# A change to a kernel

A Trainium2 kernel in Tile. Each change is traced through the code before it is run; then its result is given, and at the end why.

## The inputs

From the reference program:

~~~python
kernel_name = 'mk_adj_resnorm_d2_adj_128_c4e846'
def setup_inputs(seed: int = 0):
    np.random.seed(seed)
    _w = jnp.asarray
    def _rec_inputs():
        import jax
        import jax.numpy as jnp
        _gk = jax.random.key(seed)
        x = -0.0003929 + 0.9999 * jax.random.normal(jax.random.fold_in(_gk, 1), (16, 1024, 128), jnp.float32)
        _a = jax.random.bernoulli(jax.random.fold_in(_gk, 2), 0.015625, (1024, 1024))
        _a = jnp.logical_or(_a, jnp.swapaxes(_a, -1, -2))
        _a = jnp.logical_or(_a, jnp.eye(1024, dtype=bool))
        _af = _a.astype(jnp.float32)
        _af = _af * jax.random.uniform(jax.random.fold_in(_gk, 3), (1024, 1024), jnp.float32, 0.05, 0.00012207)
        adj = _af
        return x, adj
    x, adj = _rec_inputs()
    def _L0_gnn_setup():
        import jax, jax.numpy as jnp
        import numpy as np
        key = jax.random.key(seed)
        k1, k2, k3, k4 = jax.random.split(key, 4)
        B, N, F_in, F_out = (16, 8192, 128, 128)
        x = jax.random.normal(k1, (B, N, F_in), dtype=jnp.float32)
        adj = jax.random.uniform(k2, (N, N), dtype=jnp.float32) / N
        stdv = 1.0 / np.sqrt(F_in)
        weight = jax.random.uniform(k3, (F_in, F_out), dtype=jnp.float32, minval=-stdv, maxval=stdv)
        bias = jax.random.uniform(k4, (F_out,), dtype=jnp.float32, minval=-stdv, maxval=stdv)
        return {'x': x, 'adj': adj, 'weight': weight, 'bias': bias}
    _L0_gnn_all = _L0_gnn_setup()
    _L0_gnn_in = {k: v for k, v in _L0_gnn_all.items() if k in ('weight', 'bias', )}
    del _L0_gnn_all
    def _L1_gnn_setup():
        import jax, jax.numpy as jnp
        import numpy as np
        B, N, D = (32, 1024, 128)
        TIME_STEP = 5
        key = jax.random.key(seed)
        ks = jax.random.split(key, 12)
        s2 = 1.0 / np.sqrt(2 * D)
        s1 = 1.0 / np.sqrt(D)
        return {'input': jax.random.normal(ks[0], (B, N, D), jnp.float32), 'in_matrix': jax.random.uniform(ks[1], (N, N), jnp.float32), 'out_matrix': jax.random.uniform(ks[2], (N, N), jnp.float32), 'w3_w': jax.random.normal(ks[3], (D, 2 * D), jnp.float32) * s2, 'w3_b': jnp.zeros((D,), jnp.float32), 'u3_w': jax.random.normal(ks[4], (D, D), jnp.float32) * s1, 'u3_b': jnp.zeros((D,), jnp.float32), 'w4_w': jax.random.normal(ks[5], (D, 2 * D), jnp.float32) * s2, 'w4_b': jnp.zeros((D,), jnp.float32), 'w5_w': jax.random.normal(ks[6], (D, 2 * D), jnp.float32) * s2, 'w5_b': jnp.zeros((D,), jnp.float32), 'u5_w': jax.random.normal(ks[7], (D, D), jnp.float32) * s1, 'u5_b': jnp.zeros((D,), jnp.float32), 'time_step': TIME_STEP}
    _L1_gnn_all = _L1_gnn_setup()
    _L1_gnn_in = {k: v for k, v in _L1_gnn_all.items() if k in ('w3_w', 'w3_b', 'u3_w', 'u3_b', 'w4_w', 'w4_b', 'w5_w', 'w5_b', 'u5_w', 'u5_b', )}
    del _L1_gnn_all
    return {
        "x": x,
        "adj": adj,
        "L0_gnn_weight": _L0_gnn_in["weight"],
        "L0_gnn_bias": _L0_gnn_in["bias"],
        "L1_gnn_w3_w": _L1_gnn_in["w3_w"],
        "L1_gnn_w3_b": _L1_gnn_in["w3_b"],
        "L1_gnn_u3_w": _L1_gnn_in["u3_w"],
        "L1_gnn_u3_b": _L1_gnn_in["u3_b"],
        "L1_gnn_w4_w": _L1_gnn_in["w4_w"],
        "L1_gnn_w4_b": _L1_gnn_in["w4_b"],
        "L1_gnn_w5_w": _L1_gnn_in["w5_w"],
        "L1_gnn_w5_b": _L1_gnn_in["w5_b"],
        "L1_gnn_u5_w": _L1_gnn_in["u5_w"],
        "L1_gnn_u5_b": _L1_gnn_in["u5_b"],
    }
~~~

## The kernel

This version passes the check below. Parts that the changes do not touch are left out, as marked.

~~~python
from collections import deque
from contextlib import ExitStack, nullcontext
import concourse.bass as bass
import concourse.tile as tile
from concourse import mybir
from concourse.bass import ts
from concourse.masks import make_identity
from concourse._compat import with_exitstack
F32 = mybir.dt.float32
AF = mybir.ActivationFunctionType
ALU = mybir.AluOpType
EPS = 1e-5
STEPS = 5
QUAD = 4
@with_exitstack
def kernel_body(
    ctx: ExitStack,
    tc: tile.TileContext,
    x: bass.AP,
    adj: bass.AP,
    w0: bass.AP,
    b0: bass.AP,
# ... lines 23 to 33 left out
):
    nc = tc.nc
    B, N, D = x.shape
    P = 128
    C = N // P
    HALF = N // 2
    QT = N // 4
    SQ = 32
    CH = C // 2
    assert D == P and N == 1024 and B % QUAD == 0
    NQ = B // QUAD
    PSUM = bass.MemoryType.PSUM
    const = ctx.enter_context(tc.tile_pool(name="const", bufs=1))
    work = ctx.enter_context(tc.tile_pool(name="work", bufs=1))
    dram = ctx.enter_context(tc.tile_pool(name="dram", bufs=1, space=bass.MemoryType.DRAM))
    ps_m = ctx.enter_context(tc.tile_pool(name="ps_m", bufs=1, space=PSUM))
    rows = const.tile([P, QUAD, N], F32, name="rows")
    hid = const.tile([P, QUAD, N], F32, name="hid")
    agg = const.tile([P, QUAD, N], F32, name="agg")
    tsum = const.tile([P, 4, 2, HALF], F32, name="tsum")
    first = const.tile([P, 2, N], F32, name="first")
    hvs = const.tile([P, 2, HALF], F32, name="hvs")
    inner = [const.tile([P, 4, 2, QT], F32, name=f"inner{i}") for i in range(2)]
    ypad = [const.tile([P, N], F32, name=f"ypad{i}") for i in range(2)]
    z_of = [tsum[:, i].rearrange("p k x -> p (k x)") for i in (1, 0)]
    rh_of = [tsum[:, i].rearrange("p k x -> p (k x)") for i in (2, 3)]
    saved = dram.tile([B, P, N], F32, name="saved")
    turned = [dram.tile([16, P, 64], F32, name=f"turned{i}") for i in range(3)]
    closing = [dram.tile([16, P, 64], F32, name=f"closing{i}") for i in range(QUAD)]
    hidden = [dram.tile([16, P, 64], F32, name=f"hidden{i}") for i in range(QUAD)]
    seeded = [ps_m.tile([P, HALF], F32, name=f"seeded{i}") for i in range(2)]
    pb = ps_m.tile([P, HALF], F32, name="pb")
    turns = [0]
    def bank(name, i=None):
        if i is None:
            i = turns[0]
            turns[0] = (i + 1) % 3
        return ps_m.tile([P, HALF], F32, tag=f"g{i}", name=name)
    def as_rows(b, src):
        return src[b].rearrange("(p c) d -> p c d", c=C)
    def chunked(t):
        return t.rearrange("p (c d) -> p c d", c=C)
    def chunk_cols(t, c):
        return t.rearrange("p (n q c) -> p n c q", n=4, c=2)[:, c // 2, c % 2]
    def load(q, dst, src_of, ks=range(QUAD)):
        for k in ks:
            nc.sync.dma_start(dst[:, k], src_of(q * QUAD + k))
    def x_rows(b):
        return x[b].rearrange("(p c) d -> p (c d)", c=C)
    def saved_rows(b):
        return saved[b]
    queues = (nc.sync, nc.scalar)
# ... lines 86 to 94 left out
    power = const.tile([P, C], F32, name="power")
    nc.vector.memset(power, -0.5)
    warm = const.tile([P, 1], F32, name="warm")
    nc.scalar.copy(warm, power[:, :1])
    ident = const.tile([P, P], F32, name="ident")
    make_identity(nc, ident)
    blk = [const.tile([P, 2, CH, HALF], F32, name=f"a{i}") for i in range(2)]
    s1 = const.tile([P, CH, HALF], F32, name="s1")
    s2 = const.tile([P, CH, HALF], F32, name="s2")
    s4 = const.tile([P, CH, HALF], F32, name="s4")
    outer = {
        1: blk[0][:, 0], 2: blk[0][:, 1], 3: s4, 4: blk[1][:, 1], 5: s1, 6: s2, 7: blk[1][:, 0],
    }
    e12 = const.tile([P, 2, 4, 2, QT], F32, name="e12")
    extra = {n: const.tile([P, 3, 2, QT], F32, name=f"e{n}") for n in range(3, 8)}
    extra.update({1: e12[:, 0], 2: e12[:, 1]})
    def quarter(n, i, j):
        return outer[n][:, 2 * j : 2 * j + 2, ts(i, QT)]
    left = {}
    for n in outer:
        e = extra[n]
        left[n] = {
            1: quarter(n, 0, 0), 2: quarter(n, 0, 1), 3: e[:, 2], 4: quarter(n, 1, 1),
            5: e[:, 0], 6: e[:, 1], 7: e[:, 3] if n < 3 else quarter(n, 1, 0),
        }
    def left_sums(a11, a12, a21, a22, s1, s2, s3, s4, put=lambda op: op):
        put(nc.vector.tensor_add(s1, a21, a22))
        put(nc.vector.tensor_sub(s2, s1, a11))
        put(nc.vector.tensor_sub(s4, a12, s2))
        return put(nc.vector.tensor_sub(s3, a11, a21))
    def inner_left(n, *put):
        lt = left[n]
        left_sums(lt[1], lt[2], quarter(n, 1, 0), lt[4], lt[5], lt[6], lt[7], lt[3], *put)
    def inner_left_12():
        a = [[blk[0][:, :, 2 * j : 2 * j + 2, ts(i, QT)] for j in range(2)] for i in range(2)]
        return left_sums(*a[0], *a[1], e12[:, :, 0], e12[:, :, 1], e12[:, :, 3], e12[:, :, 2])
    def turn_adj(c):
        cols = raws[c].rearrange("p (q k) -> p k q", k=C)
        i, at = divmod(c, CH)
        for j in range(2):
            pt = bank(f"pt_adj_{c}_{j}")
            pt3 = pt.rearrange("p (k q) -> p k q", k=CH)
            for k in range(CH):
                op = nc.tensor.transpose(pt3[:, k, :], cols[:, j * CH + k, :], ident)
                if c < CH:
                    tc.keep_in_program_order(op)
            dst = blk[i][:, j, :, ts(at, P)]
            if j == 0 and i == 0:
                nc.vector.tensor_copy(dst, pt3)
            else:
                nc.scalar.copy(dst, pt3)
    for t in (pb, *seeded):
        for k in range(CH):
            nc.tensor.matmul(t[:, ts(k, P)], ident, ident, start=(k == 0), stop=True,
                             skip_group_check=True)
    for c in range(CH):
        turn_adj(c)
    last_left = inner_left_12()
    w0_sb = const.tile([P, D], F32, name="w0_sb")
    b0_bc = const.tile([P, D], F32, name="b0_bc")
    bias = const.tile([P, 8], F32, name="bias")
    bz = const.tile([P, 1], F32, name="bz")
    br = const.tile([P, 1], F32, name="br")
    bh = const.tile([P, 1], F32, name="bh")
    w_t = {n: const.tile([P, D], F32, name=f"{n}_t") for n in ("w3", "w4", "w5", "u3", "u5")}
    def layer0_weights():
        nc.sync.dma_start(w0_sb, w0)
        nc.sync.dma_start(b0_bc, bass.AP(tensor=b0.tensor, offset=b0.offset, ap=[[0, P], [1, D]]))
    raw_of = {
        "w3": (w3_w, hvs[:, 0, : 2 * D]), "w4": (w4_w, hvs[:, 0, 2 * D :]),
        "w5": (w5_w, hvs[:, 1, : 2 * D]), "u3": (u3_w, hvs[:, 1, 2 * D : 3 * D]),
        "u5": (u5_w, hvs[:, 1, 3 * D :]),
    }
    def load_layer1_weights():
        for j, v in enumerate((w3_b, w4_b, w5_b, u3_b, u5_b)):
            nc.sync.dma_start(bias[:, j : j + 1], v[:, None])
        for w, raw in raw_of.values():
            nc.sync.dma_start(raw, w)
    def layer1_weights():
        tc.keep_in_program_order(nc.vector.tensor_add(bz, bias[:, 0:1], bias[:, 3:4]))
        tc.keep_in_program_order(nc.vector.tensor_add(br, bias[:, 1:2], bias[:, 3:4]))
        tc.keep_in_program_order(nc.vector.tensor_add(bh, bias[:, 2:3], bias[:, 4:5]))
        for w, raw in raw_of.values():
            if w.shape[1] == 2 * D:
                tc.keep_in_program_order(
                    nc.vector.tensor_add(raw[:, :D], raw[:, :D], raw[:, D : 2 * D])
                )
    def turn_weights():
        for name, (_, raw) in raw_of.items():
            pt = bank(f"pt_{name}")
            tc.keep_in_program_order(nc.tensor.transpose(pt[:, :P], raw[:, :D], ident))
            nc.vector.tensor_copy(w_t[name], pt[:, :P])
    def layernorm(y, tag, store, now=False):
        n = y.shape[1]
        stats = work.tile([P, C, 6], F32, tag="stats", bufs=2, name=f"stats_{tag}")
        mv = work.tile([P, C, 2], F32, tag="mv", bufs=3, name=f"mv_{tag}")[:, :n]
        for c in range(n + 1):
            if c < n:
                pin(nc.vector.bn_stats(stats[:, c, :], y[:, c, :]))
            if c > 0:
                last_stats[0] = pin(nc.vector.bn_aggr(mv[:, c - 1, :], stats[:, c - 1, :]))
        rstd = work.tile([P, C], F32, tag="rstd", bufs=6, name=f"rstd_{tag}")[:, :n]
        shift = work.tile([P, C], F32, tag="shift", bufs=6, name=f"shift_{tag}")[:, :n]
        if now in (True, "DVE"):
            pin(nc.vector.tensor_scalar(rstd, mv[:, :, 1], EPS, None, ALU.add))
            pin(nc.vector.tensor_scalar(shift, mv[:, :, 0], -1.0, None, ALU.mult))
            nc.gpsimd.tensor_tensor(rstd, rstd, power[:, :n], ALU.pow)
            if now != "DVE":
                nc.gpsimd.tensor_tensor(shift, shift, rstd, ALU.mult)
        else:
            nc.gpsimd.tensor_scalar(rstd, mv[:, :, 1], EPS, None, ALU.add)
            nc.gpsimd.tensor_tensor(rstd, rstd, power[:, :n], ALU.pow)
            nc.gpsimd.tensor_tensor(shift, mv[:, :, 0], rstd, ALU.mult)
            nc.gpsimd.tensor_scalar(shift, shift, -1.0, None, ALU.mult)
        def apply(c):
            return nc.scalar.activation(
                y[:, c, :], y[:, c, :], AF.Identity,
                bias=shift[:, c : c + 1], scale=rstd[:, c : c + 1],
            )
        def put():
            nc.sync.dma_start(store, y)
        if now == "DVE":
            def step():
                for c in range(n):
                    pin(nc.vector.tensor_scalar(
                        y[:, c, :], y[:, c, :], shift[:, c : c + 1], rstd[:, c : c + 1],
                        ALU.add, ALU.mult,
                    ))
                put()
            return step
        elif now is True:
            for c in range(n):
                pin(apply(c))
            pin(nc.scalar.dma_start(store, y))
        else:
            for c in range(n):
                waiting.append((slot[0], lambda c=c: tc.keep_in_program_order(apply(c))))
            waiting.append((slot[0], put))
    last_stats, closed = [None], [None]
    waiting = deque()
    slot = [0]
    def drain(n, age=14, time=0):
        slot[0] += time
        while waiting and n > 0 and slot[0] - waiting[0][0] >= age:
            waiting.popleft()[1]()
            n -= 1
    def inner_sums(xs, dst):
        yield nc.vector.tensor_sub(dst[0], xs(0, 1), xs(0, 0))
        yield nc.vector.tensor_sub(dst[1], xs(1, 1), dst[0])
        yield nc.vector.tensor_sub(dst[2], xs(1, 1), xs(0, 1))
        yield nc.vector.tensor_sub(dst[3], xs(1, 0), dst[1])
    def blocks_of(src, ns):
        if ns in ((1, 2), (3,)):
            v = src.rearrange("p b (h j x) -> p b h j x", h=2, j=2)
            if ns == (1, 2):
                return lambda j, k: v[:, k, :, j]
            return lambda j, k: v[:, 2 + k, 1:2, j]
        at = {(6, 7): slice(1, 3), (5, 4): slice(0, 4, 3)}[ns]
        return lambda j, k: tsum[:, at, k, ts(j, QT)]
    def sums_of(src, ns, pinned=False):
        t = inner[0 if ns in ((1, 2), (6, 7)) else 1]
        for op in inner_sums(blocks_of(src, ns), [t[:, i, : len(ns)] for i in range(4)]):
            if pinned:
                tc.keep_in_program_order(op)
        return op
    def first_sums(src):
        return inner_sums(blocks_of(src, (1, 2)), [inner[0][:, i] for i in range(4)])
    def outer_sums(src, early=True, late=True, pinned=False):
        lo, hi = src[:, 0:2], src[:, 2:4]
        put = tc.keep_in_program_order if pinned else lambda op: op
        if early:
            put(nc.vector.tensor_sub(tsum[:, 2], hi[:, :, HALF:], hi[:, :, :HALF]))
            op = put(nc.vector.tensor_add(tsum[:, 1], tsum[:, 2], lo[:, :, :HALF]))
        if late:
            nc.vector.tensor_sub(tsum[:, 0], hi[:, :, :HALF], lo[:, :, :HALF])
            op = nc.vector.tensor_sub(tsum[:, 3], lo[:, :, HALF:], tsum[:, 1])
        return op
    def behind_closing():
        return tc.issue_after(closed[0].ins) if closed[0] else nullcontext()
    def chain(tag, src, turned, ns, results, hooks, order=(1, 5, 6, 2, 7, 3, 4)):
        xs = blocks_of(src, ns)
        t = inner[0 if ns in ((1, 2), (6, 7)) else 1]
        w = len(ns) * QT
        right = {
            1: xs(0, 0), 2: xs(1, 0), 3: xs(1, 1), 4: t[:, 3], 5: t[:, 0], 6: t[:, 1], 7: t[:, 2],
        }
# ... lines 281 to 285 left out
        pa = ps_m.tile([P, HALF], F32, tag="a", name=f"pa_{tag}")
        pc = ps_m.tile([P, HALF], F32, tag="c", name=f"pc_{tag}")
        fa, fb, fc = flat(pa), flat(pb), flat(pc)
        x11, x12, x21, x22 = results(0, 0), results(0, 1), results(1, 0), results(1, 1)
        after = {
            1: lambda: nc.scalar.copy(fb, fa),
            5: lambda: nc.scalar.copy(x22, fc),
            6: lambda: nc.scalar.copy(x12, fb),
            2: lambda: nc.scalar.copy(x11, fa),
            7: lambda: nc.vector.tensor_add(x22, fb, x22),
# ... lines 296 to 299 left out
        for item in order:
# ... lines 301 to 303 left out
            for o in part:
                n = ns[o]
                for c in range(2):
# ... lines 307 to 311 left out
                    if turned and a in (5, 6, 2) and ns in ((1, 2), (3,)) and o == c == 0:
                        tc.keep_in_program_order(product)
                    if item != a or (ns == (5, 4) and a == 4):
                        tc.keep_in_program_order(product)
            if o < len(ns) - 1:
                continue
            with tc.high_priority(), behind_closing():
                after[a]()
            drain(2 if len(ns) == 2 else 1, time=len(ns))
        for hook in hooks.get("end", ()):
            hook()
    def aggregate(tag, src, hooks, turned=True):
        c12 = agg[:, 2:4, :HALF]
        def two(t):
            return t.rearrange("p (k n) -> p k n", k=2)
        def into(t):
            v = t.rearrange("p o (k i n) -> p o k i n", k=2, i=2)
            return lambda i, k: v[:, :, k, i]
        chain(f"12_{tag}", src, turned, (1, 2), into(first), hooks.get(12, {}))
        if turned:
            sums_of(src, (3,), True)
            outer = outer_sums(src, True, False, True)
        inner_67 = sums_of(src, (6, 7), turned)
        with tc.issue_after(inner_67.ins) if turned else nullcontext():
            if turned:
                outer_sums(src, False)
            nc.vector.tensor_add(agg[:, 0:2, :HALF], two(first[:, 0]), two(first[:, 1]))
        with tc.issue_after(outer.ins) if turned else nullcontext():
            chain(
                f"3_{tag}", src, turned, (3,), lambda i, k: agg[:, 2 + k : 3 + k, ts(i, QT)],
                hooks.get(3, {}),
            )
        sums_of(src, (5, 4))
        p6, p7, p5, p4 = (src[:, k] for k in range(4))
        chain(f"67_{tag}", src, turned, (6, 7), into(src[:, 0:2]), hooks.get(67, {}))
        nc.vector.tensor_add(p6, p6, first[:, 0])
        nc.vector.tensor_add(p7, p7, p6)
        nc.vector.tensor_add(c12, c12, two(p6))
        chain(
            f"54_{tag}", src, turned, (5, 4), into(src[:, 2:4]), hooks.get(54, {}),
            order=(1, 5, 6, 2, 7, (3, (0,)), 4, (3, (1,))),
        )
        for dst, a, b in ((0, p7, p4), (1, p7, p4), (2, p7, p5), (3, p7, p5)):
            cols = ts(dst % 2, HALF)
            nc.vector.tensor_add(agg[:, dst, HALF:], a[:, cols], b[:, cols])
            if dst >= 2:
                nc.vector.tensor_add(agg[:, dst, :HALF], agg[:, dst, :HALF], p5[:, cols])
    def seed_bias():
        for po in seeded:
            with tc.high_priority():
                tc.keep_in_program_order(nc.scalar.copy(
                    po.rearrange("p (k d) -> p k d", k=CH),
                    b0_bc[:, None, :].broadcast_to([P, CH, D]),
                ))
    def project(q, k, y):
        b = q * QUAD + k
        y = chunked(y)
        for h in range(2):
# ... lines 370 to 381 left out
    in_order = tc.keep_in_program_order
    UNITS = [(k, h if k < 3 else 1 - h) for k in range(QUAD) for h in range(2)]
    part_of = [0, 1, 2]
    next_sums = [None]
    pus = {}
    def gate_first(tag, u, part=None, seed=True):
        k, h = UNITS[u]
        pu = bank(f"pu_{tag}_{k}_{h}", part if part is None else part_of[part])
        in_order(nc.tensor.matmul(
            pu, w_t["u3"], hid[:, k, ts(h, HALF)], start=True, stop=True, skip_group_check=True
        ))
        pus[u] = pu
        if seed:
            gate_seed(u)
    def gate_seed(u):
        pin(nc.scalar.copy(seeded[u % 2], pus[u]))
    def gates_begin(tag, n):
        for u in range(n):
            gate_first(tag, u, u, u < 2)
    def gate_r(u, rest=True):
        k, h = UNITS[u]
        rh, cols, pu = rh_of[k % 2], ts(h, HALF), pus.pop(u)
        in_order(nc.tensor.matmul(
            pu, w_t["w4"], agg[:, k, cols], start=False, stop=True, skip_group_check=True
        ))
        pin(nc.scalar.activation(rh[:, cols], pu, AF.Sigmoid, bias=br))
        if rest:
            gate_rh(u)
    def gate_rh(u):
        k, h = UNITS[u]
        rh, cols = rh_of[k % 2], ts(h, HALF)
        pin(nc.vector.tensor_mul(rh[:, cols], rh[:, cols], hid[:, k, cols]))
    def gate_z(u):
        k, h = UNITS[u]
        cols, pz = ts(h, HALF), seeded[u % 2]
        in_order(nc.tensor.matmul(
            pz, w_t["w3"], agg[:, k, cols], start=False, stop=True, skip_group_check=True
        ))
        pin(nc.scalar.activation(z_of[k % 2][:, cols], pz, AF.Sigmoid, bias=bz))
    def update_products(tag, k, h, part=None):
        cols = ts(h, HALF)
        ph = bank(f"ph_{tag}_{k}_{h}", part if part is None else part_of[part])
        in_order(nc.tensor.matmul(ph, w_t["w5"], agg[:, k, cols], start=True, stop=False))
# ... lines 425 to 427 left out
        return ph
    def update_half(tag, k, h, part=None, urgent=False):
        cols = ts(h, HALF)
        ph = update_products(tag, k, h, part)
        hv = rh_of[k % 2][:, cols]
        pin(nc.scalar.activation(hv, ph, AF.Tanh, bias=bh))
        pinned = in_order if urgent else pin
        if urgent and h == 1:
            next_sums[0] = first_sums(rows)
            pinned(next(next_sums[0]))
        pinned(nc.vector.tensor_sub(hv, hv, hid[:, k, cols]))
        pinned(nc.vector.tensor_mul(hv, hv, z_of[k % 2][:, cols]))
        pinned(nc.vector.tensor_add(hid[:, k, cols], hid[:, k, cols], hv))
        if urgent:
            pinned(turn_rows(k, h))
            for _ in range(2 - h):
                pinned(next(next_sums[0]))
            if h == 1:
                fetch_rows(2)
    def half_of(h):
        return (slice(None), 4) if h is None else (ts(h, HALF), 2)
    def between(k, h):
        return turned[k % 2] if h is None else turned[2][ts(h, 8)]
    def turn_rows(k, h=None, to=None):
        cols, n = half_of(h)
        to = between(k, h) if to is None else to
        t = ypad[k % 2][:, cols]
        op = nc.vector.transpose(
            t.rearrange("p (to n j c) -> p n to c j", to=4, n=n, c=2),
            hid[:, k, cols].rearrange("p (n to i c) -> p n to c i", to=4, n=n, c=2),
        )
        tc.keep_in_program_order(nc.sync.dma_start(
            to.rearrange("g p x -> p g x"), t.rearrange("p (g x) -> p g x", x=64)
        ))
        return op
    def fetch_rows(k, h=None, come=None, dst=None):
        cols, n = half_of(h)
        come = between(k, h) if come is None else come
        dst = rows[:, k] if dst is None else dst
        src = come.rearrange("(to n) (s j) x -> to j (n s) x", n=n, s=4)
        for to in range(4):
            tc.keep_in_program_order(nc.sync.dma_start(
                dst[ts(to, SQ), cols].rearrange("j (m x) -> j m x", x=64), src[to]
            ))
    def turn_hidden(k, y, stage):
        v = y.rearrange("p (n c a j) -> p a n c j", n=4, c=2, a=4)
        w = 4 // len(stage)
        for f, t in enumerate(stage):
            if w == 4:
                nc.vector.transpose(t.rearrange("p (a n i c) -> p a n c i", a=4, n=4, c=2), v)
            else:
                for a in range(w):
                    nc.vector.transpose(
                        t[:, ts(a, QT)].rearrange("p (n i c) -> p n c i", n=4, c=2),
                        v[:, w * f + a],
                    )
            nc.sync.dma_start(
                hidden[k][ts(f, 4 * w)].rearrange("g p x -> p g x"),
                t.rearrange("p (g x) -> p g x", x=64),
            )
    def fetch_hidden(k):
        src = hidden[k].rearrange("(a n) (b j) x -> a j (n b) x", a=4, b=4)
        for a in range(4):
            nc.sync.dma_start(
                hid[ts(a, SQ), k].rearrange("j (m x) -> j m x", x=64), src[a]
            )
    def to_hidden(k):
        turn_hidden(k, rows[:, k], [agg[:, 2 * (k % 2) + f, HALF:] for f in range(2)])
        fetch_hidden(k)
    def turn(name, k, h):
        pt = bank(name)
        pt3 = pt.rearrange("p (k q) -> p k q", k=CH)
        for c in range(CH):
            pin(nc.tensor.transpose(pt3[:, c, :], chunk_cols(hid[:, k], h * CH + c), ident))
        return pt3
    def finish_half(q, k, h, y):
        cols = ts(h, CH)
        pt = turn(f"pt1_{q * QUAD + k}_{h}", k, h)
        with tc.high_priority():
            pin(nc.vector.tensor_add(y[:, cols, :], pt, y[:, cols, :]))
    def finish(q, k, y):
        for h in range(2):
            finish_half(q, k, h, chunked(y))
    def normalize(q, k, y, now=False):
        b = q * QUAD + k
        layernorm(chunked(y), f"1_{b}", as_rows(b, out), now)
    def normalize_part(q, k, cols, y, now):
# ... lines 515 to 517 left out
        )
    def call(f, *args):
        return lambda: f(*args)
    def projections(q):
# ... lines 522 to 525 left out
        hooks = {a: [call(project, q, k, ys[k])] for k, a in enumerate((5, 2, 3, "end"))}
# ... lines 527 to 529 left out
        for at in (ts(0, CH // 2), ts(1, CH // 2)):
# ... lines 531 to 540 left out
        put = tc.keep_in_program_order
# ... lines 542 to 548 left out
    def turn_rest():
        for c in range(CH, C):
            turn_adj(c)
            if c % 2:
                outer_s1(c // 2 - 2)
    def outer_s1(at):
        cols = ts(at, QT)
        nc.vector.tensor_add(s1[:, :, cols], outer[7][:, :, cols], outer[4][:, :, cols])
    def outer_left():
        put = tc.keep_in_program_order
# ... lines 559 to 561 left out
    for q in range(NQ):
        room = rooms[q % 2]
        hooks = {}
        if q == 0:
# ... lines 566 to 569 left out
            }
            hooks[67] = {1: [call(inner_left, 5), call(inner_left, 4)]}
            layer0_weights()
            with tc.issue_after(last_left.ins):
                sums_of(rows, (1, 2))
        else:
            hooks[12] = projections(q - 1)
            hooks[12][6] += [call(sums_of, room, (3,)), call(outer_sums, room, False, True)]
        def fetch(q=q):
            drain(99, 0)
            if q == 0:
                for dst, b in [(hid[:, k], QUAD + k) for k in range(QUAD)] + [
                    (ypad[k], k) for k in range(2)
                ]:
                    tc.keep_in_program_order(nc.gpsimd.dma_start(dst, x_rows(b)))
                load_layer1_weights()
                return
            for k in range(2):
                nc.sync.dma_start(ypad[k], x_rows(q * QUAD + k))
            if q + 1 < NQ:
                load(q + 1, rooms[(q + 1) % 2], x_rows)
            else:
                load(0, rows, saved_rows)
        def ahead(room):
            sums_of(room, (1, 2))
            outer_sums(room, True, False)
        hooks.setdefault(67, {})["end"] = [fetch]
        hooks[54] = {7: [call(ahead, rooms[(q + 1) % 2])]}
        if q == 1:
            hooks[54][5] = [layer1_weights]
            hooks[54][4] = [turn_weights]
        if q == 0:
            with tc.issue_after(last_left.ins):
                aggregate(f"x{q}", room, hooks, False)
        else:
# ... lines 605 to 620 left out
    def ending(q, tag):
        strict[0] = True
        for k in range(QUAD):
            if k > 0:
                for f in (gate_first, None):
                    for u in (2 * k, 2 * k + 1):
                        if f:
                            f(tag, u)
                        else:
                            gate_r(u)
                            gate_z(u)
                if k < QUAD - 1:
                    drain(99, 0)
                finish(q, k - 1, rows[:, k - 1])
                if k < QUAD - 1:
                    normalize(q, k - 1, rows[:, k - 1])
            if k < QUAD - 1:
                for h in range(2):
                    update_half(tag, k, h)
        z, rh = z_of[k % 2], rh_of[k % 2]
        y = rows[:, k]
        rest = [t.rearrange("p a b c -> p (a b c)")[:, :HALF] for t in inner]
        for h in (1, 0):
            cols = ts(h, HALF)
            nc.gpsimd.tensor_mul(rest[h], z[:, cols], hid[:, k, cols])
            nc.gpsimd.tensor_sub(rest[h], hid[:, k, cols], rest[h])
        pieces = {1: [slice(HALF, N)], 0: [slice(0, QT), slice(QT, HALF)]}
        ph = {h: update_products(tag, k, h) for h in (1, 0)}
        for h in (1, 0):
            drain(5 if h else 4, 0)
            normalize_part(q, k - 1, ts(1 - h, CH), rows[:, k - 1], False)
            for cols in pieces[h]:
                at = slice(cols.start % HALF, (cols.stop - 1) % HALF + 1)
                pin(nc.scalar.activation(rh[:, cols], ph[h][:, at], AF.Tanh, bias=bh))
                pin(nc.vector.tensor_mul(rh[:, cols], rh[:, cols], z[:, cols]))
        drain(99, 0)
        steps = []
        for cols in (slice(CH, C), slice(0, 2), slice(2, CH)):
            h, n = cols.start // CH, cols.stop - cols.start
            pt3 = bank(f"pt_end_{cols.start}").rearrange("p (c d) -> p c d", c=CH)[:, :n]
            for part, src in enumerate((rest[h], rh[:, ts(h, HALF)])):
                v = src.rearrange("p (n q c) -> p n c q", n=2, c=2)
                for c in range(n):
                    at = cols.start % CH + c
                    pin(nc.tensor.matmul(
                        pt3[:, c, :], v[:, at // 2, at % 2], ident,
                        start=(part == 0 and c == 0), stop=(part == 1), skip_group_check=True,
                    ))
            pin(nc.vector.tensor_add(chunked(y)[:, cols], pt3, chunked(y)[:, cols]))
            steps.append(normalize_part(q, k, cols, y, True if h else "DVE"))
        for step in steps[1:]:
            step()
    for q in range(NQ):
        for s in range(STEPS):
# ... lines 675 to 690 left out
            else:
                hooks = {54: {}}
            last = s == STEPS - 1
            end = last and q == NQ - 1
            k = s if q else s - 1
            if q < NQ - 1 and 0 <= k < QUAD:
                hooks[3] = {1: [call(next_load, q + 1, k)]}
                hooks[67] = {1: [call(next_turn, k)]}
            if q > 0 and s > 0:
                hooks.setdefault(67, {})[5] = [call(close_load, q - 1, s - 1)]
                hooks[54] = {6: [call(close, q - 1, s - 1)]}
            if q == s == 0:
                hooks[54][3, (0,)] = [call(gates_begin, tag, 3)]
            hooks[54][4] = [call(gate_r, 0, False)]
            hooks[54][3, (1,)] = [call(gate_z, 0)]
            aggregate(tag, rows, hooks, s > 0)
            if end:
                load(q, rows, saved_rows)
            elif last:
                load(q + 1, rows, saved_rows)
            with behind_closing():
                gate_rh(0)
            if not end:
                gate_seed(2)
            gate_r(1)
            gate_z(1)
            if end:
                turns[0] = part_of[2]
                ending(q, tag)
                break
            def updated(k):
                if last:
                    turn_rows(k, None, closing[k])
                    fetch_hidden(k)
                elif k < 3:
                    turn_rows(k)
                    if k < 2:
                        fetch_rows(k)
            def step_update(u, part):
                k, h = UNITS[u]
                if last and u == 4:
                    sums_of(rows, (1, 2))
                    sums_of(rows, (3,))
                update_half(tag, k, h, part, not last and k == 3)
                if u % 2:
                    updated(k)
            for u in range(3, 8):
                gate_first(tag, u, (u - 3) % 3)
                step_update(u - 3, (u - 2) % 3)
                gate_r(u - 1)
                gate_z(u - 1)
            step_update(5, 2)
            gate_r(7)
            gate_z(7)
            step_update(6, 0)
            step_update(7, 1)
            part_of.insert(0, part_of.pop())
            then = f"{q}_{s + 1}" if not last else f"{q + 1}_0"
            gates_begin(then, 2 if q == NQ - 1 and s == STEPS - 2 else 3)
            if not last:
                fetch_rows(3, 1)
                fetch_rows(3, 0)
_INS = [
    "x", "adj", "L0_gnn_weight", "L0_gnn_bias",
    "L1_gnn_w3_w", "L1_gnn_w3_b", "L1_gnn_u3_w", "L1_gnn_u3_b", "L1_gnn_w4_w", "L1_gnn_w4_b",
    "L1_gnn_w5_w", "L1_gnn_w5_b", "L1_gnn_u5_w", "L1_gnn_u5_b",
]
_OUTS = [((16, 1024, 128), "float32")]
def kernel(**inputs):
# ... lines 760 to 766 left out
    for name in _INS:
        a = _np.ascontiguousarray(inputs[name])
        arrays[f"in_{name}_dram"] = a
        args.append(nc.dram_tensor(f"in_{name}_dram", a.shape, _mybir.dt.from_np(a.dtype), kind="ExternalInput").ap())
    for i, (shape, dtype) in enumerate(_OUTS):
        dt = _mybir.dt.from_np(_np.dtype(dtype))
        args.append(nc.dram_tensor(f"out_{i}_dram", shape, dt, kind="ExternalOutput").ap())
# ... lines 774 to 779 left out
~~~

## The check

Each version is built for the chip and then run in the instruction-level simulator with its race detector on. The run must end, and the outputs must be finite and agree with the reference within bounds. A version can fail by a data race, a semaphore race, a deadlock, NaN or inf, wrong values, a read of memory that it has not written, or a refusal by the build. The simulator fills memory that was never written with NaN and refuses most reads of bytes that still belong to an earlier tile. Tile gives a tile its slot at its first write; tiles of one tag take their slots in the order in which the code first writes them, while other ready work may be reordered; a deadlock over slots is found when the kernel is built.

## Change 1, to the kernel above

~~~diff
--- before.py
+++ after.py
@@ -58,7 +58,7 @@
     z_of = [tsum[:, i].rearrange("p k x -> p (k x)") for i in (1, 0)]
     rh_of = [tsum[:, i].rearrange("p k x -> p (k x)") for i in (2, 3)]
     saved = dram.tile([B, P, N], F32, name="saved")
-    turned = [dram.tile([16, P, 64], F32, name=f"turned{i}") for i in range(3)]
+    turned = [dram.tile([16, P, 64], F32, name=f"turned{i}") for i in range(QUAD)]
     closing = [dram.tile([16, P, 64], F32, name=f"closing{i}") for i in range(QUAD)]
     hidden = [dram.tile([16, P, 64], F32, name=f"hidden{i}") for i in range(QUAD)]
     seeded = [ps_m.tile([P, HALF], F32, name=f"seeded{i}") for i in range(2)]
@@ -105,7 +105,8 @@
     outer = {
         1: blk[0][:, 0], 2: blk[0][:, 1], 3: s4, 4: blk[1][:, 1], 5: s1, 6: s2, 7: blk[1][:, 0],
     }
-    e12 = const.tile([P, 2, 4, 2, QT], F32, name="e12")
+    e12 = const.tile([P, 2, 3, 2, QT], F32, name="e12")
+    start3 = hvs.rearrange("p n (o q) -> p n o q", o=2)
     extra = {n: const.tile([P, 3, 2, QT], F32, name=f"e{n}") for n in range(3, 8)}
     extra.update({1: e12[:, 0], 2: e12[:, 1]})
     def quarter(n, i, j):
@@ -115,7 +116,7 @@
         e = extra[n]
         left[n] = {
             1: quarter(n, 0, 0), 2: quarter(n, 0, 1), 3: e[:, 2], 4: quarter(n, 1, 1),
-            5: e[:, 0], 6: e[:, 1], 7: e[:, 3] if n < 3 else quarter(n, 1, 0),
+            5: e[:, 0], 6: e[:, 1], 7: start3[:, n - 1] if n < 3 else quarter(n, 1, 0),
         }
     def left_sums(a11, a12, a21, a22, s1, s2, s3, s4, put=lambda op: op):
         put(nc.vector.tensor_add(s1, a21, a22))
@@ -127,7 +128,11 @@
         left_sums(lt[1], lt[2], quarter(n, 1, 0), lt[4], lt[5], lt[6], lt[7], lt[3], *put)
     def inner_left_12():
         a = [[blk[0][:, :, 2 * j : 2 * j + 2, ts(i, QT)] for j in range(2)] for i in range(2)]
-        return left_sums(*a[0], *a[1], e12[:, :, 0], e12[:, :, 1], e12[:, :, 3], e12[:, :, 2])
+        return left_sums(*a[0], *a[1], e12[:, :, 0], e12[:, :, 1], start3, e12[:, :, 2])
+    def settle_left_12():
+        for n in (1, 2):
+            nc.scalar.copy(quarter(n, 1, 0), left[n][7])
+            left[n][7] = quarter(n, 1, 0)
     def turn_adj(c):
         cols = raws[c].rearrange("p (q k) -> p k q", k=C)
         i, at = divmod(c, CH)
@@ -156,7 +161,10 @@
     bz = const.tile([P, 1], F32, name="bz")
     br = const.tile([P, 1], F32, name="br")
     bh = const.tile([P, 1], F32, name="bh")
-    w_t = {n: const.tile([P, D], F32, name=f"{n}_t") for n in ("w3", "w4", "w5", "u3", "u5")}
+    w_t = {n: const.tile([P, D], F32, name=f"{n}_t") for n in ("u3", "u5")}
+    split = const.tile([P, 10, D], F32, name="split")
+    SPLIT = {"w4": 0, "w3": 2, "w5": 4}
+    gate_left = {a: split[:, i] for a, i in {1: 0, 2: 1, 3: 9, 4: 3, 5: 6, 6: 7, 7: 8}.items()}
     def layer0_weights():
         nc.sync.dma_start(w0_sb, w0)
         nc.sync.dma_start(b0_bc, bass.AP(tensor=b0.tensor, offset=b0.offset, ap=[[0, P], [1, D]]))
@@ -179,11 +187,33 @@
                 tc.keep_in_program_order(
                     nc.vector.tensor_add(raw[:, :D], raw[:, :D], raw[:, D : 2 * D])
                 )
+                low, high = raw[:, None, :64], raw[:, None, 64:D]
+                tc.keep_in_program_order(nc.vector.tensor_copy(
+                    raw[:, D : 2 * D].rearrange("p (e x) -> p e x", e=2),
+                    high.broadcast_to([P, 2, 64]),
+                ))
+                tc.keep_in_program_order(nc.vector.tensor_copy(high, low))
     def turn_weights():
         for name, (_, raw) in raw_of.items():
             pt = bank(f"pt_{name}")
-            tc.keep_in_program_order(nc.tensor.transpose(pt[:, :P], raw[:, :D], ident))
-            nc.vector.tensor_copy(w_t[name], pt[:, :P])
+            if name in w_t:
+                tc.keep_in_program_order(nc.tensor.transpose(pt[:, :P], raw[:, :D], ident))
+                nc.vector.tensor_copy(w_t[name], pt[:, :P])
+                continue
+            for f in range(2):
+                tc.keep_in_program_order(
+                    nc.tensor.transpose(pt[:, ts(f, P)], raw[:, ts(f, P)], ident)
+                )
+            i = SPLIT[name]
+            nc.vector.tensor_copy(
+                split[:, i : i + 2], pt[:, : 2 * P].rearrange("p (f d) -> p f d", f=2)
+            )
+        left_sums(*(split[:, i] for i in (0, 1, 2, 3, 6, 7, 8, 9)))
+    def whole_weights():
+        for to, (name, i) in enumerate(SPLIT.items(), 6):
+            for f in range(2):
+                nc.scalar.copy(split[ts(f, 64), to], split[ts(f, 64), i + f])
+            w_t[name] = split[:, to]
     def layernorm(y, tag, store, now=False):
         n = y.shape[1]
         stats = work.tile([P, C, 6], F32, tag="stats", bufs=2, name=f"stats_{tag}")
@@ -238,11 +268,11 @@
         while waiting and n > 0 and slot[0] - waiting[0][0] >= age:
             waiting.popleft()[1]()
             n -= 1
-    def inner_sums(xs, dst):
-        yield nc.vector.tensor_sub(dst[0], xs(0, 1), xs(0, 0))
-        yield nc.vector.tensor_sub(dst[1], xs(1, 1), dst[0])
-        yield nc.vector.tensor_sub(dst[2], xs(1, 1), xs(0, 1))
-        yield nc.vector.tensor_sub(dst[3], xs(1, 0), dst[1])
+    def inner_sums(xs, dst, engine=nc.vector):
+        yield engine.tensor_sub(dst[0], xs(0, 1), xs(0, 0))
+        yield engine.tensor_sub(dst[1], xs(1, 1), dst[0])
+        yield engine.tensor_sub(dst[2], xs(1, 1), xs(0, 1))
+        yield engine.tensor_sub(dst[3], xs(1, 0), dst[1])
     def blocks_of(src, ns):
         if ns in ((1, 2), (3,)):
             v = src.rearrange("p b (h j x) -> p b h j x", h=2, j=2)
@@ -320,7 +350,7 @@
             drain(2 if len(ns) == 2 else 1, time=len(ns))
         for hook in hooks.get("end", ()):
             hook()
-    def aggregate(tag, src, hooks, turned=True):
+    def aggregate(tag, src, hooks, turned=True, pairs=False):
         c12 = agg[:, 2:4, :HALF]
         def two(t):
             return t.rearrange("p (k n) -> p k n", k=2)
@@ -351,11 +381,18 @@
             f"54_{tag}", src, turned, (5, 4), into(src[:, 2:4]), hooks.get(54, {}),
             order=(1, 5, 6, 2, 7, (3, (0,)), 4, (3, (1,))),
         )
+        sums = gate_sums(0, nc.vector) if pairs else iter(())
         for dst, a, b in ((0, p7, p4), (1, p7, p4), (2, p7, p5), (3, p7, p5)):
             cols = ts(dst % 2, HALF)
             nc.vector.tensor_add(agg[:, dst, HALF:], a[:, cols], b[:, cols])
-            if dst >= 2:
+            if dst == 0:
+                next(sums, None)
+            elif dst == 1:
+                deque(sums, 0)
+            else:
                 nc.vector.tensor_add(agg[:, dst, :HALF], agg[:, dst, :HALF], p5[:, cols])
+        if pairs:
+            deque(gate_sums(1, nc.gpsimd), 0)
     def seed_bias():
         for po in seeded:
             with tc.high_priority():
@@ -444,21 +481,131 @@
                 pinned(next(next_sums[0]))
             if h == 1:
                 fetch_rows(2)
+    SIDES = ((0, 1), (1, 0))
+    z_to = (z_of, [agg[:, k] for k in range(2)])
+    r_to = (rh_of, [first[:, k] for k in range(2)])
+    gate_right = (
+        first.rearrange("p a (b x) -> p (a b) x", b=2),
+        inner[1].rearrange("p i o q -> p i (o q)"),
+    )
+    steps_of_h = inner[0].rearrange("p i o q -> p i (o q)")
+    BANKS = (
+        {"pa": ("g0", "g1"), "pc": ("s0", "s1"), "pb": ("b", "c"), "ph0": ("g2", "a"),
+         "ph1": ("g0", "g1")},
+        {"pa": ("s0", "s1"), "pc": ("b", "c"), "pb": ("g2", "a"), "ph0": ("g0", "g1"),
+         "ph1": ("s0", "s1")},
+    )
+    held = {}
+    standing = {"s0": seeded[0], "s1": seeded[1], "b": pb}
+    def take(tag, p, role):
+        held[p, role] = [
+            standing[i] if i in standing
+            else ps_m.tile([P, HALF], F32, tag=i, name=f"{role}_{tag}_{2 * p + e}")
+            for e, i in enumerate(BANKS[p][role])
+        ]
+        return held[p, role]
+    def side(p, j):
+        return ts(SIDES[p][j], HALF)
+    def gate_sums(p, engine):
+        return inner_sums(
+            lambda i, j: agg[:, 2 * p + i, side(p, j)],
+            [gate_right[p][:, i] for i in range(4)], engine,
+        )
+    def steps_along(p):
+        for e in range(2):
+            h = hid[:, 2 * p + e]
+            nc.gpsimd.tensor_sub(steps_of_h[:, 2 * p + e], h[:, side(p, 1)], h[:, side(p, 0)])
+    def seed_pair(tag, p, role):
+        for e, t in enumerate(take(tag, p, role)):
+            k = 2 * p + e
+            h = hid[:, k, side(p, 0)] if role == "pa" else steps_of_h[:, k]
+            in_order(nc.tensor.matmul(
+                t, w_t["u3"], h, start=True, stop=True, skip_group_check=True
+            ))
+    def times_h(p, e, cols):
+        r = r_to[p][e][:, cols]
+        nc.vector.tensor_mul(r, r, hid[:, 2 * p + e, cols])
+    def gate_product(tag, p, a):
+        n1, n2 = side(p, 0), side(p, 1)
+        right = {1: agg[:, 2 * p, n1], 2: agg[:, 2 * p + 1, n1], 3: agg[:, 2 * p + 1, n2]}
+        right.update({a: gate_right[p][:, i] for i, a in enumerate((5, 6, 7, 4))})
+        role = {1: "pa", 2: "pa", 5: "pc", 3: "pc"}.get(a, "pb")
+        for e in range(2):
+            at = ts(e, 64)
+            in_order(nc.tensor.matmul(
+                held[p, role][e], gate_left[a][at], right[a][at], start=False, stop=True,
+                skip_group_check=True,
+            ))
+        if a == 1:
+            take(tag, p, "pb")
+        for e in range(2):
+            pa, pb_, pc = (held[p, i][e] for i in ("pa", "pb", "pc"))
+            z, r = z_to[p][e], r_to[p][e]
+            if a == 1:
+                nc.scalar.copy(pb_, pa)
+            elif a == 5:
+                nc.scalar.copy(z[:, n2], pc)
+            elif a == 6:
+                nc.scalar.copy(r[:, n2], pb_)
+            elif a == 2:
+                nc.scalar.activation(r[:, n1], pa, AF.Sigmoid, bias=br)
+                times_h(p, e, n1)
+            elif a == 3:
+                nc.vector.tensor_add(r[:, n2], pc, r[:, n2])
+                nc.scalar.activation(r[:, n2], r[:, n2], AF.Sigmoid, bias=br)
+                times_h(p, e, n2)
+            elif a == 7:
+                nc.vector.tensor_add(z[:, n2], pb_, z[:, n2])
+                nc.scalar.activation(z[:, n2], z[:, n2], AF.Sigmoid, bias=bz)
+            else:
+                nc.scalar.activation(z[:, n1], pb_, AF.Sigmoid, bias=bz)
+    def carry(tag, p, j):
+        to = take(tag, p, f"ph{j}")
+        for f in range(2):
+            for e in range(2):
+                at = ts(e, 64)
+                in_order(nc.tensor.matmul(
+                    to[e], split[at, SPLIT["w5"] + f], agg[at, 2 * p + f, side(p, j)],
+                    start=(f == 0), stop=True, skip_group_check=True,
+                ))
+    def gates_of_pair(tag, p):
+        for a in (1, "n1", 2, 5, 6, 3, 7, "n2", 4):
+            if a in ("n1", "n2"):
+                carry(tag, p, int(a[1]) - 1)
+            else:
+                gate_product(tag, p, a)
+    def reset_products(p, j):
+        for e in range(2):
+            in_order(nc.tensor.matmul(
+                held[p, f"ph{j}"][e], w_t["u5"], r_to[p][e][:, side(p, j)], start=False,
+                stop=True, skip_group_check=True,
+            ))
+    def update(p, j, e, put=lambda op: op):
+        cols, k = side(p, j), 2 * p + e
+        hv = rh_of[e][:, cols]
+        nc.scalar.activation(hv, held[p, f"ph{j}"][e], AF.Tanh, bias=bh)
+        nc.gpsimd.tensor_sub(hv, hv, hid[:, k, cols])
+        put(nc.vector.tensor_mul(hv, hv, z_to[p][e][:, cols]))
+        put(nc.vector.tensor_add(hid[:, k, cols], hid[:, k, cols], hv))
     def half_of(h):
         return (slice(None), 4) if h is None else (ts(h, HALF), 2)
     def between(k, h):
-        return turned[k % 2] if h is None else turned[2][ts(h, 8)]
-    def turn_rows(k, h=None, to=None):
+        return turned[k] if h is None else turned[k][ts(h, 8)]
+    def turn_rows(k, h=None, to=None, paired=False):
         cols, n = half_of(h)
-        to = between(k, h) if to is None else to
         t = ypad[k % 2][:, cols]
         op = nc.vector.transpose(
             t.rearrange("p (to n j c) -> p n to c j", to=4, n=n, c=2),
             hid[:, k, cols].rearrange("p (n to i c) -> p n to c i", to=4, n=n, c=2),
         )
-        tc.keep_in_program_order(nc.sync.dma_start(
-            to.rearrange("g p x -> p g x"), t.rearrange("p (g x) -> p g x", x=64)
-        ))
+        t = t.rearrange("p (g x) -> p g x", x=64)
+        if paired:
+            p, e = divmod(k, 2)
+            moves = [(between(2 * p + f, h)[:, ts(e, 64)], t[ts(f, 64)]) for f in range(2)]
+        else:
+            moves = [(between(k, h) if to is None else to, t)]
+        for to, t in moves:
+            tc.keep_in_program_order(nc.sync.dma_start(to.rearrange("g p x -> p g x"), t))
         return op
     def fetch_rows(k, h=None, come=None, dst=None):
         cols, n = half_of(h)
@@ -492,8 +639,26 @@
                 hid[ts(a, SQ), k].rearrange("j (m x) -> j m x", x=64), src[a]
             )
     def to_hidden(k):
-        turn_hidden(k, rows[:, k], [agg[:, 2 * (k % 2) + f, HALF:] for f in range(2)])
+        p, e = divmod(k, 2)
+        for f in range(2):
+            t = agg[:, 2 * (k % 2) + f, HALF:]
+            v = rows[:, 2 * p + f].rearrange("p (n c e a j) -> p e a n c j", n=4, c=2, e=2, a=2)
+            for a in range(2):
+                nc.vector.transpose(
+                    t[:, ts(a, QT)].rearrange("p (n i c) -> p n c i", n=4, c=2), v[:, e, a]
+                )
+            nc.sync.dma_start(
+                hidden[k][ts(f, 8)].rearrange("g p x -> p g x"),
+                t.rearrange("p (g x) -> p g x", x=64),
+            )
         fetch_hidden(k)
+    def load_pairs(q):
+        for p in range(2):
+            for f in range(2):
+                dst = rows[:, 2 * p + f].rearrange("p (c e x) -> p c e x", c=C, e=2)
+                for e in range(2):
+                    src = saved[q * QUAD + 2 * p + e].rearrange("p (c f x) -> p c f x", c=C, f=2)
+                    nc.sync.dma_start(dst[:, :, e], src[:, :, f])
     def turn(name, k, h):
         pt = bank(name)
         pt3 = pt.rearrange("p (k q) -> p k q", k=CH)
@@ -578,6 +743,7 @@
         def fetch(q=q):
             drain(99, 0)
             if q == 0:
+                settle_left_12()
                 for dst, b in [(hid[:, k], QUAD + k) for k in range(QUAD)] + [
                     (ypad[k], k) for k in range(2)
                 ]:
@@ -589,7 +755,7 @@
             if q + 1 < NQ:
                 load(q + 1, rooms[(q + 1) % 2], x_rows)
             else:
-                load(0, rows, saved_rows)
+                load_pairs(0)
         def ahead(room):
             sums_of(room, (1, 2))
             outer_sums(room, True, False)
@@ -699,57 +865,70 @@
             if q > 0 and s > 0:
                 hooks.setdefault(67, {})[5] = [call(close_load, q - 1, s - 1)]
                 hooks[54] = {6: [call(close, q - 1, s - 1)]}
-            if q == s == 0:
-                hooks[54][3, (0,)] = [call(gates_begin, tag, 3)]
-            hooks[54][4] = [call(gate_r, 0, False)]
-            hooks[54][3, (1,)] = [call(gate_z, 0)]
-            aggregate(tag, rows, hooks, s > 0)
             if end:
+                hooks[54][4] = [call(gate_r, 0, False)]
+                hooks[54][3, (1,)] = [call(gate_z, 0)]
+                aggregate(tag, rows, hooks)
                 load(q, rows, saved_rows)
-            elif last:
-                load(q + 1, rows, saved_rows)
-            with behind_closing():
-                gate_rh(0)
-            if not end:
-                gate_seed(2)
-            gate_r(1)
-            gate_z(1)
-            if end:
+                with behind_closing():
+                    gate_rh(0)
+                gate_r(1)
+                gate_z(1)
                 turns[0] = part_of[2]
                 ending(q, tag)
                 break
-            def updated(k):
+            hooks[54][5] = [call(steps_along, 0), call(steps_along, 1)]
+            hooks[54][3, (0,)] = [call(seed_pair, tag, 0, "pa")]
+            hooks[54][4] = [call(seed_pair, tag, 0, "pc")]
+            aggregate(tag, rows, hooks, s > 0, True)
+            if last:
+                load_pairs(q + 1)
+            final = q == NQ - 1 and s == STEPS - 2
+            gates_of_pair(tag, 0)
+            for j in range(2):
+                reset_products(0, j)
+                for e in range(2):
+                    update(0, j, e)
+            for k in range(2):
                 if last:
                     turn_rows(k, None, closing[k])
                     fetch_hidden(k)
-                elif k < 3:
-                    turn_rows(k)
-                    if k < 2:
-                        fetch_rows(k)
-            def step_update(u, part):
-                k, h = UNITS[u]
-                if last and u == 4:
-                    sums_of(rows, (1, 2))
-                    sums_of(rows, (3,))
-                update_half(tag, k, h, part, not last and k == 3)
-                if u % 2:
-                    updated(k)
-            for u in range(3, 8):
-                gate_first(tag, u, (u - 3) % 3)
-                step_update(u - 3, (u - 2) % 3)
-                gate_r(u - 1)
-                gate_z(u - 1)
-            step_update(5, 2)
-            gate_r(7)
-            gate_z(7)
-            step_update(6, 0)
-            step_update(7, 1)
-            part_of.insert(0, part_of.pop())
-            then = f"{q}_{s + 1}" if not last else f"{q + 1}_0"
-            gates_begin(then, 2 if q == NQ - 1 and s == STEPS - 2 else 3)
+                else:
+                    turn_rows(k, None, None, not final)
             if not last:
-                fetch_rows(3, 1)
-                fetch_rows(3, 0)
+                for k in range(2):
+                    fetch_rows(k)
+            seed_pair(tag, 1, "pa")
+            seed_pair(tag, 1, "pc")
+            gates_of_pair(tag, 1)
+            if final:
+                whole_weights()
+            if last:
+                sums_of(rows, (1, 2))
+                sums_of(rows, (3,))
+                for j in range(2):
+                    reset_products(1, j)
+                    for e in range(2):
+                        update(1, j, e)
+                for k in (2, 3):
+                    turn_rows(k, None, closing[k])
+                    fetch_hidden(k)
+            else:
+                sums = first_sums(rows)
+                for j in range(2):
+                    reset_products(1, j)
+                in_order(next(sums))
+                for j, h in enumerate(SIDES[1]):
+                    for e in range(2):
+                        update(1, j, e, in_order)
+                    in_order(next(sums))
+                    for k in (2, 3):
+                        in_order(turn_rows(k, h, None, not final))
+                    for k in (2, 3):
+                        fetch_rows(k, h)
+                in_order(next(sums))
+            if final:
+                gates_begin(f"{q}_{s + 1}", 2)
 _INS = [
     "x", "adj", "L0_gnn_weight", "L0_gnn_bias",
     "L1_gnn_w3_w", "L1_gnn_w3_b", "L1_gnn_u3_w", "L1_gnn_u3_b", "L1_gnn_w4_w", "L1_gnn_w4_b",
~~~

### Trace

1. Hunks in order.
   - `turned` grows to 4 DRAM tiles.
   - `e12` goes from 4 to 3 blocks. `start3` views `hvs` as [P,2,2,256], and `left[1][7]`, `left[2][7]` point there.
   - `settle_left_12` copies them into `quarter(n,1,0)`.
   - `w_t` keeps u3 and u5. `split` is [P,10,D], and `gate_left` indexes it.
   - `layer1_weights` and `turn_weights` build the feature halves. `whole_weights` rebuilds full matrices.
   - `inner_sums` gains `engine`, and `aggregate` gains `pairs`.
   - New gate code uses banks g0–g2, s0, s1, a, b, c and buffers `first`, `inner`, `agg`, `tsum`.
   - `turn_rows` gains `paired`; `to_hidden` and `load_pairs` use the pair layout.
   - The step loop is rewritten; only the end step keeps the unit code.

2. Space. `split` adds 10·512 = 5120 bytes. Removed are three `w_t` tiles (1536 bytes) and one block of `e12` (2·2·256·4 = 4096 bytes). SBUF falls by 512 bytes. No new PSUM tag appears: g0, g1, g2, a, c, two `seeded` and `pb` make eight banks.

3. Does `start3` in `hvs` collide with the raw weights? `inner_left_12` writes it and chain 12 at q=0 reads it. In `fetch` at the end of chain 67, `settle_left_12()` is traced before `load_layer1_weights()`, so the DMAs into `hvs` follow the copies. The target `quarter(1,1,0)` is the a21 quarter of `outer[1]`, which is none of the seven left operands. Outer s2 and s4 need it, and chains 6 and 3 have consumed those by then. The body of `outer_left` is left out, but outer 6, 7 and 3 must exist before their chains. Whether `raws` or `rooms` use `hvs` is not printed.

4. Weight halves. After the sum, `raw[:, D:2D]` becomes (high, high), then `copy(high, low)` makes `raw[:, :D]` (low, low). Reading high precedes overwriting it. The transpose of `raw[:, ts(f,P)]` gives W[:, 64f+x] at partition 64e+x for both e. Split indices are w4: 0,1; w3: 2,3; w5: 4,5. `left_sums` fills s1=6, s2=7, s3=8, s4=9. `gate_left` maps 3→9, 5→6, 6→7, 7→8, which agrees.

5. Algebra of the gates. Rows are w4 (r) and w3 (z). B11=`agg[2p,n1]`, B21=`agg[2p+1,n1]`, B12 and B22 are at n2.
   - T1=B12−B11, T2=B22−T1, T3=B22−B12, and the fourth is B21−T2, zipped to (5,6,7,4).
   - `pa` is seeded U·h1 and `pc` U·(h2−h1).
   - r[n1] = P1+P2+Uh1.
   - r[n2] = (P1+P6+Uh1)+(P5+P3+U(h2−h1)).
   - z[n2] = (P1+P6+P7+Uh1)+(P5+U(h2−h1)).
   - z[n1] = P1+P6+P7+P4+Uh1.
   All four are the Winograd outputs plus U·h of the right half. `z[:, n2]` is saved after 5, before 3 is added to `pc`. Correct.

6. Do any two row tiles meet in one bank? `e` picks partitions 0–63 or 64–127 in both operands, and list position `e` in `BANKS`. Position 0 holds only g0, s0, b, g2; position 1 only g1, s1, c, a. The Trainium skill (PSUM page) makes colliding row tiles software's burden; here one bank never sees both. Full-height matmuls (`u3`, `u5`) use all row groups, and matmuls complete in program order.

7. Written bits for `pb`. `nc.scalar.copy(pb_, pa)` followed by `start=False` needs bits already set, since by the skill's PSUM page ScalarE writes leave them alone. Pair 0 uses b and c. c was last filled by `pc_54`, full width because two outputs of 256 columns fill 512; b is standing, set at the warm-up, and later by pair 1's `pc` seed over 512 columns. Pair 1 uses g2 and a, where `carry` for ph0 of pair 0 wrote all 512 columns. The chain's own flags are left out. No printed `start=True` on these banks covers less than 512 columns after those writes, so the bits hold.

8. Slot order. Pair 0: pa g0,g1 at hook (3,(0,)); pb c at product 1; ph0 g2,a at n1; ph1 g0,g1 at n2, after the sigmoid of product 2 releases pa. Pair 1: pa s0,s1; pc b,c after product 4 of pair 0; pb g2,a after the tanh of ph0; ph0 g0,g1 after the tanh of ph1; ph1 s0,s1 after product 2. Each reuse follows its releasing reader in code, so no cycle.
   A `bank()` call inside the aggregate after the seeds would block, yet the old loop carried three held banks over whole aggregates with the same hooks. `close` is not printed.

9. SBUF reuse. `gate_right[0]` is `first`, written at the end of the aggregate after `p6 += first[:,0]`. Pair 1's r also goes to `first`, after pair 0's products. `inner[1]` holds pair 1's sums after chain 54 is finished with it. `inner[0]` holds `steps_of_h`, written at hook 54[5] after chain 67; the next `first_sums` and `sums_of(rows,(1,2))` are traced after `seed_pair(tag,1,"pc")`. z of pair 1 goes to `agg[:,0:2]`, last read by pair 0's `carry`. All order is by Tile's tracking.
   `gate_sums(0)`: dst 0 finishes `agg[:,0]` before T1; dst 1 finishes `agg[:,1]` before the rest.

10. Layout. `load_pairs` puts feature half f of batches e=0,1 in `rows[:,2p+f]` at column 128c+64e+x, so `agg` has partition 64e+x. `carry` multiplies `split[at, 4+f]` by `agg[at, 2p+f]`, which matches. Paired `turn_rows` sends `t[ts(f,64)]` to `turned[2p+f]` rows ts(e,64): 32-row blocks 2f,2f+1 become blocks 2e,2e+1, and `fetch_rows` reads s=4 blocks. Both writers of `turned[2p+f]` are traced before either fetch in each pair. `to_hidden` picks `v[:, e, a]` of `rows[:,2p+f]`, giving block 2f+a of batch e. Consistent.

11. Does `steps_along` read `hid` early at q=s=0? It reads all four entries at 54[5]. The lines placing `to_hidden` are left out. The source `rows[:,2:4]` is overwritten by `x22` after product 5 of chain 54, so those calls can hardly come later. Whether 54[5] replaces an entry set in the unseen lines cannot be told.

12. Last q. At s=3 `final` is true: `turn_rows` is unpaired, so the end aggregate (no `pairs`) sees whole batches. `whole_weights` runs after `gates_of_pair(1)`, overwriting split 6,7,8 whose last readers are traced before. Partition f·64 takes `split[ts(f,64), i+f]`, the right half. `w_t["w3"]` and `w_t["w4"]` exist before `gate_r` and `gate_z` at the end. `gates_begin(...,2)` takes g0,g1 once pair 1's tanh has read ph0; `gate_seed` copies into seeded banks whose bits ph1 set. `first_sums` is advanced 1+2+1 = 4 times, its number of yields.

13. Engine legality. `gpsimd` operands are `hid`, `agg`, `inner`, `tsum`: SBUF only. VectorE adds have one PSUM input each. 64-row operands start at partition 0 or 64. Nothing refused is seen.

14. No fault is found in the printed lines. The riskiest access is the accumulation onto `pb` in freshly taken banks, closed by `carry`'s `start=(f == 0)` over all 512 columns for pair 1 and by the preceding full-width chain for pair 0. The remaining risk lies in unseen hooks. The forecast is a pass.

Verdict before the run: it passes the check (chance of passing: 77 in 100).

### Result

The version passed the check. It also gave the right result on a Trainium2 chip.

## Why change 1 passed

A near version deadlocked:

~~~text
DeadlockException: Deadlock detected!
Tile pb_0_0_2_2047 (needed by I-2049, InstTensorCopy from kernel.py::545) is waiting for a slot of tag 'g2' of pool 'ps_m' (bufs=1); all of that tag's slots are held by ph0_0_0_0_1962.
Tile pb_0_0_3_2048 (needed by I-2050, InstTensorCopy from kernel.py::545) is waiting for a slot of tag 'a' of pool 'ps_m' (bufs=1); all of that tag's slots are held by ph0_0_0_1_1963.
If the tiles on a line above must be live at the same time, raise bufs= for their tag or give some of them another tag.
  line 953, in kernel: with _tile.TileContext(nc) as tc:
~~~

From that version to this one:

~~~diff
--- before.py
+++ after.py
@@ -570,7 +570,7 @@
                 ))
     def gates_of_pair(tag, p):
-        for a in (1, None, 2, 5, 6, 3, 7, None, 4):
-            if a is None:
-                carry(tag, p, int((p, "ph0") in held))
+        for a in (1, "n1", 2, 5, 6, 3, 7, "n2", 4):
+            if a in ("n1", "n2"):
+                carry(tag, p, int(a[1]) - 1)
             else:
                 gate_product(tag, p, a)
~~~

The easiest break is in `held`, which outlives a step. `reset_products(0, 0)` and `update(0, 0, e)` use whatever tile `held[0, "ph0"]` names, so `carry` must take new `ph0` tiles in every step. `for a in (1, "n1", 2, 5, 6, 3, 7, "n2", 4)` with `carry(tag, p, int(a[1]) - 1)` does so: j=0 at "n1", j=1 at "n2".

The near version chose j by `int((p, "ph0") in held)`. In step `0_0` that gives 0, then 1. In the next step the entry already exists, so both calls give 1. `held[0, "ph0"]` still names `ph0_0_0_0_1962` and `ph0_0_0_1_1963`, and that step's reset products and tanh use them again.

Their slots `g2` and `a` therefore stay held into the next step. `pb_0_0_2_2047` and `pb_0_0_3_2048`, pair 1's tiles of step `0_0`, need those slots first, and the later step depends on their results. The message names exactly these holders and waiters. The deciding rule, that a slot is freed only after every access to its tile, comes from Tile's release rule; the stale entry is read from the code.

The trace in hindsight. The forecast was right. Step 8 decided it: pair 1's `pb` takes `g2` and `a` "after the tanh of ph0", and each reuse follows its releasing reader. That holds here because "n1" always selects j=0. The step followed one kernel step only and did not ask whether `held` is renewed in the next one, which is where the near version broke. The recounts agree: 512 bytes saved, eight banks, four yields of `first_sums`. Step 3 rested on the unseen `outer_left` and `raws`, step 7 on the chain's unseen flags, step 8 on the unseen `close`, and step 11 on unseen hook entries. The pass in the simulator and the right result on the chip settle these doubts for this version.

To carry over. When a change keeps tiles in a Python dictionary across loop trips, trace the second trip as well: check that every entry is replaced before it is used, because a test for a key's presence gives another answer once the key exists, and a later access through a stale entry keeps its tile's PSUM slot held until that access.
